# A change to a kernel

A Trainium2 kernel in raw Bass. Each change is traced through the code before it is run; then its result is given, and at the end why.

## The inputs

From the reference program:

~~~python
kernel_name = 'mk_recurrent_d2_jaxref_r8_d0f701'
~~~

The reference program's inputs, by name, type and shape:

~~~text
L0_attn_q: float32 [2, 1024, 256]
L0_attn_Wq: float32 [256, 2048]
L0_attn_bq: float32 [2048]
L0_attn_Wk: float32 [256, 128]
L0_attn_bk: float32 [128]
L0_attn_Wv: float32 [256, 128]
L0_attn_bv: float32 [128]
L0_attn_Wo: float32 [2048, 256]
L0_attn_bo: float32 [256]
L0_ffn_router_weight: float32 [64, 256]
L0_ffn_e_bias: float32 [64]
L0_ffn_w_gate: float32 [64, 256, 88]
L0_ffn_w_up: float32 [64, 256, 88]
L0_ffn_w_down: float32 [64, 88, 256]
L0_ffn_sh_gate: float32 [256, 88]
L0_ffn_sh_up: float32 [256, 88]
L0_ffn_sh_down: float32 [88, 256]
L1_attn_weight_qkv: float32 [384, 256]
L1_attn_weight_proj: float32 [256, 256]
L1_ffn_w_fc: float32 [1024, 256]
L1_ffn_w_proj: float32 [256, 1024]
~~~

## The kernel

This version passes the check below. Parts that the changes do not touch are left out, as marked.

~~~python
from contextlib import ExitStack
import concourse.bass as bass
from concourse import mybir
F32 = mybir.dt.float32
F16 = mybir.dt.float16
I32 = mybir.dt.int32
ACT = mybir.ActivationFunctionType
ALU = mybir.AluOpType
AX = mybir.AxisListType
P = 128
BATCH, SEQ, D = 2, 1024, 256
NTOK = BATCH * SEQ
NT = NTOK // P
KH = D // P
HQ, DH = 16, 128
NE, FF, TOPK, GROUPS, TOPG = 64, 88, 8, 8, 4
PER_G = NE // GROUPS
CAP = 128
ROUTE_SCALE = 2.5
NH1, NKV1, HD1 = 16, 4, 16
REP1 = NH1 // NKV1
GS1 = (REP1 + 2) * HD1
QKV1 = NKV1 * GS1
FF1 = 4 * D
QB = 128.0
EPS_LN, EPS_Q = 1e-5, 1e-6
SA, SB = 8, 16
GE = 16
NGE = NE // GE
BIG, SENTINEL = 3.0e38, -3.0e38
SKIP = 1.0e6
XR = 8
WG = 2
WR = 5
YS = 4
EARLY = 1
LATE = 4
STEPS = 4
BESIDE = (NT - EARLY - LATE) * STEPS
POOL_T0 = 10
SUM_AT, TERN_AT = 18, (22, 30, 38, 46)
SC = 4
NP = NT // 2
GT = 2
PREP = 11
ORDER = [p + NP * i for p in range(NP) for i in range(2)]
def beside(n):
    done, now = n * BESIDE // NE, (n + 1) * BESIDE // NE
    return (EARLY + done // STEPS, done % STEPS) if now > done else None
GATE_AT = (4, 6, 8)
MOMENTS_AT = (12, 14)
LATE_STEPS = [(i, step) for i in range(NT - LATE, NT) for step in range(STEPS)]
NEWTON, ROW_STEPS = 11, 8
RSQRT_SEED = 1597463007.0
WSCALE = 256.0
def build(nc, q, Wk, bk, Wv, bv, Wo, bo, rw, eb, wg, wu, wd, sg, su, sd, wqkv, wpo, wfc, wpj, out):
    x_v = q.rearrange("b (t p) d -> p (b t) d", p=P)
    out_v = out.rearrange("b (t p) d -> p (b t) d", p=P)
    tok_d = nc.dram_tensor("tok_d", (NTOK + P, D + NE), F32, kind="Internal").ap()
    acc_d = [nc.dram_tensor(f"acc_d{i}", (NTOK + P, D), F32, kind="Internal").ap() for i in range(2)]
    slot_d = nc.dram_tensor("slot_d", (NE * CAP,), F32, kind="Internal").ap()
    tok_v = tok_d.rearrange("(t p) d -> p t d", p=P)
    acc_v = [a.rearrange("(t p) d -> p t d", p=P) for a in acc_d]
    with ExitStack() as ctx:
        def sb(name, shape, dt=F32):
            return ctx.enter_context(nc.sbuf_tensor(name, shape, dt))
        def sem(name):
            return ctx.enter_context(nc.semaphore(name))
        two = [ctx.enter_context(nc.psum_tensor(f"two{i}", [P, 1024], F32)) for i in range(4)]
        def bk_(i):
            return two[i // 2][:, (i % 2) * 512:(i % 2) * 512 + 512]
        x = sb("x", [P, NT, D])
        xn = sb("xn", [P, NT, D])
        kT = sb("kT", [P, NTOK])
        vT = sb("vT", [P, NTOK])
        v = sb("v", [P, NT, DH])
        wfcT = sb("wfcT", [P, KH, FF1], F16)
        wpjT = sb("wpjT", [P, FF1 // P, D], F16)
        wqT_hi = sb("wqT_hi", [P, KH, QKV1], F16)
        wqT_lo = sb("wqT_lo", [P, KH, QKV1], F16)
        wpoT = sb("wpoT", [P, KH, D])
        WoS = sb("WoS", [P, D])
        rwT = sb("rwT", [P, KH, NE])
        sgu = sb("sgu", [P, 2, KH, FF])
        sdn = sb("sdn", [FF, D])
        bkc = sb("bkc", [P, 1])
        bks = sb("bks", [P, 1])
        bvc = sb("bvc", [P, 1])
        bo_b = sb("bo_b", [P, D])
        eb_b = sb("eb_b", [P, NE])
        ident = sb("ident", [P, P])
        ident16 = sb("ident16", [P, P], F16)
        ones = sb("ones", [P, P])
        ones16 = sb("ones16", [P, P], F16)
        before16 = sb("before16", [P, P], F16)
        tid_i = sb("tid_i", [P, NT], I32)
        tid = sb("tid", [P, NT])
        trash_i = sb("trash_i", [P, 1], I32)
        trash = sb("trash", [P, 1])
        diag = sb("diag", [P, GE])
        st = sb("st", [P, NT, 6])
        mv = sb("mv", [P, NT, 2])
        rstd = sb("rstd", [P, NT])
        gsum = sb("gsum", [P, 2])
        gwv = sb("gwv", [P, 2])
        thr = sb("thr", [P, 2])
        nthr = sb("nthr", [P, 2])
        gsp = sb("gsp", [P, NT, 12])
        gr = sb("gr", [P, NT, 12])
        mx8 = sb("mx8", [P, NT, 8])
        rep8 = sb("rep8", [P, NT, 8])
        gmask = sb("gmask", [P, NT, GROUPS])
        den = sb("den", [P, NT])
        rden = sb("rden", [P, NT])
        empty = sb("empty", [P, NE])
        slotR = sb("slotR", [P, NGE * SB])
        slotE = sb("slotE", [NE, CAP])
        idxE = sb("idxE", [P, NE], I32)
        nmax = sb("nmax", [P, NT])
        rsum = sb("rsum", [P, NT])
        rinv = sb("rinv", [P, NT])
        A = sb("A", [P, 8192])
        xT = A[:, 0:4096].rearrange("p (t k n) -> p t k n", t=NT, k=KH)
        Wo_s = A[:, 4096:8192].rearrange("p (h n) -> p h n", h=HQ)
        sh_t, sh_a = A[0:FF, 6144:6656], A[0:FF, 6656:7168]
        sh_h = [A[0:FF, 7168 + 512 * i:7680 + 512 * i] for i in range(2)]
        probs = [A[:, 1024 * i:1024 * i + 1024] for i in range(2)]
        probT = [A[:, 2048 + 1024 * i:3072 + 1024 * i].rearrange("p (i j) -> p i j", i=8) for i in range(2)]
        s0 = A[:, 4096:8192].rearrange("p (t d) -> p t d", t=NT)
        F = sb("F", [P, 15104])
        def f_te(i):
            return F[:, 1024 * i:1024 * i + 1024].rearrange("p (t e) -> p t e", t=NT)
        s_sig, s_sc, s_masked, s_rep, s_sel, s_w = f_te(0), f_te(1), f_te(4), f_te(5), f_te(6), f_te(7)
        t_hi1 = F[:, 2048:2560].rearrange("p (g j) -> p g j", j=4)
        t_lo1 = F[:, 2560:3072].rearrange("p (g j) -> p g j", j=4)
        t_hi2, t_m2, t_l2, t_lo2 = [F[:, 3072 + 256 * i:3328 + 256 * i].rearrange("p (g j) -> p g j", j=2)
                                    for i in range(4)]
        t_hi3, t_m3, t_l3, t_lo3 = [F[:, 4096 + 128 * i:4224 + 128 * i].rearrange("p (g j) -> p g j", j=1)
                                    for i in range(4)]
        pos_i, b_i, a_i = f_te(2).bitcast(I32), f_te(3).bitcast(I32), f_te(4).bitcast(I32)
        rw_s = F[0:NE, 5120:5120 + D]
        Wk_s, Wv_s = [F[:, 6144 + 256 * i:6400 + 256 * i].rearrange("p (k n) -> p k n", k=KH) for i in range(2)]
        H = F[:, 8192:10752].bitcast(F16)
        sel16 = H[:, 0:1024].rearrange("p (e t) -> p e t", t=NT)
        cum16 = H[:, 1024:2048].rearrange("p (e t) -> p e t", t=NT)
        keep16 = H[:, 2048:3072].rearrange("p (e t) -> p e t", t=NT)
        a16 = H[:, 3072:4096].rearrange("p (t e) -> p t e", t=NT)
        b16 = H[:, 4096:5120].rearrange("p (t e) -> p t e", t=NT)
        slot_m = F[:, 0:1024].rearrange("p (g e) -> p g e", e=GE)
        hot_a = F[:, 10752:14848].bitcast(F16).rearrange("p (t e a) -> p t e a", t=NT, a=SA)
        wfc_s = F[:, 0:2048].rearrange("p (c d) -> p c d", c=FF1 // P)
        wpj_s = F[:, 2048:4096].rearrange("p (c d) -> p c d", c=KH)
        wqkv_s = F[:, 4096:4864].rearrange("p (c d) -> p c d", c=QKV1 // P)
        wpo_s = F[:, 4864:5376].rearrange("p (c d) -> p c d", c=KH)
        tern_tmp = F[:, 8704:10752]
        acc1 = F[:, 10752:14848].rearrange("p (t d) -> p t d", t=NT)
        oT = [F[:, 14848 + 128 * i:14976 + 128 * i] for i in range(2)]
        at = [0]
        def l1(n):
            at[0] += n
            assert at[0] <= 10752, at
            return F[:, at[0] - n:at[0]]
        hiT = [l1(512).bitcast(F16) for _ in range(2)]
        loT = [l1(512).bitcast(F16) for _ in range(2)]
        hi16 = [l1(512).bitcast(F16) for _ in range(GT)]
        lo16 = [l1(512).bitcast(F16) for _ in range(GT)]
        xq = [l1(GT * D).rearrange("p (q d) -> p q d", q=GT) for _ in range(2)]
        qT_hi = l1(GT * D // 2).bitcast(F16).rearrange("p (q k n) -> p q k n", q=GT, k=KH)
        qT_lo = l1(GT * D // 2).bitcast(F16).rearrange("p (q k n) -> p q k n", q=GT, k=KH)
        s1 = [l1(GT * D).rearrange("p (q d) -> p q d", q=GT) for _ in range(2)]
        qkv1 = [l1(QKV1).rearrange("p (g c) -> p g c", c=GS1) for _ in range(2)]
        kv0 = [l1(NKV1 * 2 * HD1).rearrange("p (g c) -> p g c", c=2 * HD1) for _ in range(2)]
        pr = l1(D).rearrange("p (g r d) -> p g r d", r=REP1, d=HD1)
        dk, dv, hv, mid = [l1(NKV1 * HD1).rearrange("p (g d) -> p g d", d=HD1) for _ in range(4)]
        att = l1(GT * D).rearrange("p (s n) -> p s n", s=2)
        tg = [l1(GT * D).rearrange("p (s d) -> p s d", s=2) for _ in range(2)]
        tz = l1(GT * D).rearrange("p (q d) -> p q d", q=GT)
        zu = l1(GT * D).rearrange("p (q d) -> p q d", q=GT)
        W = sb("W", [P, 8192])
        hot_b = W[:, :].bitcast(F16).rearrange("p (b t e) -> p b t e", b=SB, t=NT)
        ring = [W[:, 1216 * r:1216 * r + 1216] for r in range(3)] + [F[:, 5376 + 1216 * r:6592 + 1216 * r] for r in range(2)]
        wgu = [w[:, 0:704].rearrange("p (e m k f) -> p e m k f", e=WG, m=2, k=KH) for w in ring]
        wdn = [w[0:FF, 704:1216].rearrange("p (e n) -> p e n", e=WG) for w in ring]
        xg = [W[:, 3648 + 320 * r:3968 + 320 * r] for r in range(7)] + [F[:, 7808:8128]]
        xgT = [W[:, 5888 + 256 * r:6144 + 256 * r].rearrange("p (k n) -> p k n", k=KH) for r in range(2)]
        hT = [W[0:FF, 6400 + 128 * r:6528 + 128 * r] for r in range(2)]
        eth = [W[:, 6656 + 128 * r:6656 + 128 * r + FF] for r in range(2)]
        h = [W[:, 6912 + 128 * r:6912 + 128 * r + FF] for r in range(2)]
        gu = [bk_(6 + r)[:, 0:2 * FF] for r in range(2)]
        hT_bank = [bk_(6 + r)[0:FF, 256:256 + CAP] for r in range(2)]
        ysb = [W[:, 7168 + 256 * r:7424 + 256 * r] for r in range(YS)]
        hid = [W[:, 2048 * i:2048 * i + 2048].rearrange("p (q f) -> p q f", q=GT) for i in range(2)]
        sq = [W[:, 4096 + FF1 * i:4096 + FF1 * i + FF1] for i in range(GT)]
        attT = W[:, 6144:6144 + GT * D].rearrange("p (s k n) -> p s k n", s=2, k=KH)
        st1 = sb("st1", [P, GT, 6])
        mv1 = sb("mv1", [P, GT, 2])
        amax, qscale, hsum, nmean, ssq, hscale, hbias, tmpc = [
            sb(n, [P, GT]) for n in ("amax", "qscale", "hsum", "nmean", "ssq", "hscale", "hbias", "tmpc")]
        kvscale, fcscale, zhalf = [[sb(f"{n}{i}", [P, GT]) for i in range(2)] for n in ("kvscale", "fcscale", "zhalf")]
        gwc = sb("gwc", [P, 2])
        nv, ny, nt2 = [sb(n, [P, 4 * GT]) for n in ("nv", "ny", "nt2")]
        ni = sb("ni", [P, 4 * GT], I32)
        dif, td = [sb(n, [P, NH1]) for n in ("dif", "td")]
        ld_x = [sem(f"ld_x{c}") for c in range(4)]
        ld_w0 = sem("ld_w0")
        ld_w1 = sem("ld_w1")
        ld_wo = sem("ld_wo")
        ld_w2 = sem("ld_w2")
        ld_sh = sem("ld_sh")
        ld_e = [sem(f"ld_e{r}") for r in range(WR)]
        consts = sem("consts")
        pool_seq = sem("pool_seq")
        wos_done = sem("wos_done")
        dve = sem("dve_seq")
        act = sem("act_seq")
        ln1_var, ln1_std, xn_ready, xn_stored, w_ready, w_stored = [sem(n) for n in (
            "ln1_var", "ln1_std", "xn_ready", "xn_stored", "w_ready", "w_stored")]
        rwT_ps, rwT_ready, xT_ps, xT_ready, logits_ps, tanh_ready, bks_ready = [sem(n) for n in (
            "rwT_ps", "rwT_ready", "xT_ps", "xT_ready", "logits_ps", "tanh_ready", "bks_ready")]
        kv_ps, kv_ready, vt_ps, v_ready, gsum_ready, gw_ps, gw_ready, tern_ready, prep_ps, prep_ready, prep_lo = [sem(n) for n in (
            "kv_ps", "kv_ready", "vt_ps", "v_ready", "gsum_ready", "gw_ps", "gw_ready", "tern_ready", "prep_ps", "prep_ready", "prep_lo")]
        sel_ready, pos_ps, hot_a_ready, tid_ready, hot_ready, slot_ps, slotR_ready, slot_out, slot_in, idx_ps, idxE_ready = [
            sem(n) for n in ("sel_ready", "pos_ps", "hot_a_ready", "tid_ready", "hot_ready", "slot_ps", "slotR_ready", "slot_out", "slot_in",
                             "idx_ps", "idxE_ready")]
        sgu_ps, stanh_ready, shT_ready, sdn_ps, sy_ready, acc_init = [sem(n) for n in (
            "sgu_ps", "stanh_ready", "shT_ready", "sdn_ps", "sy_ready", "acc_init")]
        xg_ld = [sem(f"xg_ld{r}") for r in range(XR)]
        xgT_ps, xgT_ready, gu_ps, gtanh_ready, h_ready, hT_ps, hT_ready, y_ps, y_ready = [sem(n) for n in (
            "xgT_ps", "xgT_ready", "gu_ps", "gtanh_ready", "h_ready", "hT_ps", "hT_ready", "y_ps", "y_ready")]
        y_added = [sem(f"y_added{i}") for i in range(2)]
        acc_ld = [sem(f"acc_ld{i}") for i in range(NP)]
        sc_ps, nmax_ready, probs_ready, pT_ps, pT_act, pT_dve, o_ps, oT_ready, wo_ps, s0_ready = [sem(n) for n in (
            "sc_ps", "nmax_ready", "probs_ready", "pT_ps", "pT_act", "pT_dve", "o_ps", "oT_ready", "wo_ps", "s0_ready")]
        acc_ready, gate_ready, silu_ready, x1_ready, xq_ready, qT_ps, qT_hi_ready, qT_lo_ready = [sem(n) for n in (
            "acc_ready", "gate_ready", "silu_ready", "x1_ready", "xq_ready", "qT_ps", "qT_hi_ready", "qT_lo_ready")]
        scale_ready, qkv_ps, qkv_ready, prod_ready, dif_ready, td_ready, att0_ready, att_ready, attT_ps, attT_ready, s1_ps, s1_ready = [
            sem(n) for n in ("scale_ready", "qkv_ps", "qkv_ready", "prod_ready", "dif_ready", "td_ready", "att0_ready",
                             "att_ready", "attT_ps",
                             "attT_ready", "s1_ps", "s1_ready")]
        fc_ps, gelu_ready, nmean_ready, sq_ready, zhalf_ready, hi_ready, lo_ready, hT1_ps, hT1_ready = [
            sem(n) for n in ("fc_ps", "gelu_ready", "nmean_ready", "sq_ready", "zhalf_ready",
                             "hi_ready", "lo_ready", "hT1_ps", "hT1_ready")]
        z_ps, ztanh_ready, zu_ready, out_ready, out_stored = [sem(n) for n in (
            "z_ps", "ztanh_ready", "zu_ready", "out_ready", "out_stored")]
        def pair(a, p):
            return a.rearrange("p (s i) d -> p s i d", s=2)[:, :, p, :]
        def heads(a):
            return a.unsqueeze(2).to_broadcast([P, NKV1, REP1, HD1])
        att_h = [att[:, s_, :].rearrange("p (g r d) -> p g r d", r=REP1, d=HD1) for s_ in range(2)]
        block = ctx.enter_context(nc.Block())
        @block.sync
        def _(sp):
            for c in range(4):
                sp.dma_start(x[:, 4 * c:4 * c + 4, :], x_v[:, 4 * c:4 * c + 4, :]).then_inc(ld_x[c], 16)
            sp.dma_start(rw_s, rw).then_inc(ld_w0, 16)
            sp.dma_start(eb_b[:, :], eb.rearrange("(a n) -> a n", a=1).to_broadcast([P, NE])).then_inc(ld_w0, 16)
            for dst, src in ((Wk_s, Wk), (Wv_s, Wv)):
                sp.dma_start(dst[:, :, :], src.rearrange("(p k) n -> p k n", k=KH)).then_inc(ld_w0, 16)
            for dst, src in ((bkc, bk), (bvc, bv)):
                sp.dma_start(dst[:, :], src.rearrange("(p a) -> p a", a=1)).then_inc(ld_w0, 16)
            sp.dma_start(Wo_s, Wo.rearrange("(h p) n -> p h n", p=P)).then_inc(ld_wo, 16)
            for m, src in enumerate((sg, su)):
                sp.dma_start(sgu[:, m, :, :], src.rearrange("(p k) f -> p k f", k=KH)).then_inc(ld_sh, 16)
            sp.dma_start(sdn[:, :], sd).then_inc(ld_sh, 16)
            sp.dma_start(bo_b[:, :], bo.rearrange("(a n) -> a n", a=1).to_broadcast([P, D])).then_inc(ld_sh, 16)
            for c in range(4):
                sp.wait_ge(xn_ready, 4 * c + 4)
                sp.dma_start(tok_v[:, 4 * c:4 * c + 4, 0:D], xn[:, 4 * c:4 * c + 4, :]).then_inc(xn_stored, 16)
            sp.wait_ge(xn_ready, NT)
            sp.dma_start(tok_d[NTOK:NTOK + P, 0:D], xn[:, 0, :]).then_inc(xn_stored, 16)
            sp.wait_ge(w_ready, 1)
            sp.dma_start(tok_v[:, 0:NT, D:D + NE], s_w).then_inc(w_stored, 16)
            sp.dma_start(tok_d[NTOK:NTOK + P, D:D + NE], s_w[:, 0, :]).then_inc(w_stored, 16)
            def load_experts(g):
                r, e = g % WR, g * WG
                for m, src in enumerate((wg, wu)):
                    sp.dma_start(wgu[r][:, :, m, :, :].rearrange("p e k f -> p e (k f)"),
                                 src[e:e + WG].rearrange("e (p k) f -> p e (k f)", k=KH)).then_inc(ld_e[r], 16)
                sp.dma_start(wdn[r], wd[e:e + WG].rearrange("e f n -> f e n")).then_inc(ld_e[r], 16)
            sp.wait_ge(slot_ps, 1)
            load_experts(0)
            sp.wait_ge(slotR_ready, 1)
            sp.dma_start(slot_d.rearrange("(g p b) -> p g b", p=P, b=SB),
                         slotR[:, :].rearrange("p (g b) -> p g b", b=SB)).then_inc(slot_out, 16)
            sp.wait_ge(slot_out, 16)
            sp.dma_start(slotE[:, :], slot_d.rearrange("(e s) -> e s", s=CAP)).then_inc(slot_in, 16)
            sp.wait_ge(w_stored, 32)
            for g in range(1, WR):
                load_experts(g)
            for g in range(WR, NE // WG):
                sp.wait_ge(y_ps, WG * (g - WR + 1))
                load_experts(g)
                if 1 <= g - WR <= 4:
                    m, c = divmod(g - WR - 1, 2)
                    cs = slice((4, 1)[m] * c, (4, 1)[m] * (c + 1))
                    sp.dma_start((wfc_s, wpj_s)[m][:, cs, :],
                                 (wfc, wpj)[m].rearrange("(c p) d -> p c d", p=P)[:, cs, :]).then_inc(ld_w1, 16)
                if g - WR == 5:
                    sp.dma_start(wqkv_s, wqkv.rearrange("(c p) d -> p c d", p=P)).then_inc(ld_w2, 16)
                    sp.dma_start(wpo_s, wpo.rearrange("(c p) d -> p c d", p=P)).then_inc(ld_w2, 16)
            for i in range(2):
                sp.wait_ge(y_added[i], 16 * (NE // 2))
            for p in range(NP):
                for a, dst in zip(acc_v, (xn, acc1)):
                    sp.dma_start(pair(dst, p), a[:, 0:NT, :].rearrange("p (s i) d -> p s i d", s=2)[:, :, p, :])\
                        .then_inc(acc_ld[p], 16)
            for p in range(NP):
                for q_ in range(GT):
                    t = p + NP * q_
                    sp.wait_ge(out_ready, GT * p + q_ + 1)
                    sp.dma_start(out_v[:, t, :], x[:, t, :]).then_inc(out_stored, 16)
            sp.wait_ge(out_stored, 16 * NT)
        @block.gpsimd
        def _(pool):
            step = [0]
            def then(ins):
                step[0] += 1
                ins.then_inc(pool_seq, 1)
                pool.wait_ge(pool_seq, step[0])
            then(pool.memset(ident[:, :], 0.0))
            then(pool.affine_select(out=ident[:, :], in_=ident[:, :], compare_op=ALU.not_equal, fill=1.0,
                                    base=0, pattern=[[-1, P]], channel_multiplier=1))
            then(pool.tensor_copy(ident16[:, :], ident[:, :]))
            then(pool.memset(ones[:, :], 1.0))
            then(pool.memset(ones16[:, :], 1.0))
            then(pool.memset(before16[:, :], 0.0))
            then(pool.affine_select(out=before16[:, :], in_=before16[:, :], compare_op=ALU.is_gt, fill=-1.0,
# ... lines 328 to 349 left out
            def gather(n):
                if n >= XR:
                    pool.wait_ge(y_ready, n - XR + 1)
                pool.indirect_dma_start(out=xg[n % XR], out_offset=None, in_=tok_d[:, :],
                                        in_offset=bass.IndirectOffsetOnAxis(ap=idxE[:, n:n + 1], axis=0))\
                    .then_inc(xg_ld[n % XR], 16)
# ... lines 356 to 365 left out
            for n in range(NE):
# ... lines 367 to 371 left out
                pool.indirect_dma_start(out=acc_d[n % 2][:, :],
                                        out_offset=bass.IndirectOffsetOnAxis(ap=idxE[:, n:n + 1], axis=0),
                                        in_=ysb[n % YS], in_offset=None, compute_op=ALU.add)\
                    .then_inc(y_added[n % 2], 16)
            def total(p):
                pool.wait_ge(acc_ld[p], 32)
                pool.tensor_tensor(pair(xn, p), pair(xn, p), pair(acc1, p), ALU.add).then_inc(acc_ready, 1)
            def add_gated(p):
                pool.wait_ge(silu_ready, p + 1)
                pool.wait_ge(s0_ready, 2 * p + 2)
                then(pool.tensor_tensor(tg[p % 2], tg[p % 2], pair(s0, p), ALU.mult))
                pool.tensor_tensor(pair(x, p), pair(x, p), tg[p % 2], ALU.add).then_inc(x1_ready, 1)
            def score_products(p):
# ... lines 385 to 391 left out
                then(pool.tensor_tensor(dv, new[:, :, GS1 - HD1:GS1], old[:, :, HD1:2 * HD1], ALU.subtract))
                then(pool.tensor_scalar(hv, dv, 0.5, None, ALU.mult))
                then(pool.tensor_tensor(mid, hv, old[:, :, HD1:2 * HD1], ALU.add))
            def attend(p):
                pool.wait_ge(td_ready, p + 1)
                if p:
                    pool.wait_ge(attT_ps, p)
                then(pool.tensor_tensor(att_h[1], heads(hv), td[:, :].rearrange("p (g r) -> p g r", r=REP1).unsqueeze(3)
                                        .to_broadcast([P, NKV1, REP1, HD1]), ALU.mult))
                pool.tensor_tensor(att_h[1], att_h[1], heads(mid), ALU.add).then_inc(att_ready, 1)
            def low(n):
                pool.wait_ge(hi_ready, n + 1)
                pool.tensor_tensor(lo16[n % GT], hid[n // GT % 2][:, n % GT, :], hi16[n % GT], ALU.subtract)\
                    .then_inc(lo_ready, 1)
            def finish(n):
                q_, t = n % GT, n // GT + NP * (n % GT)
                pool.wait_ge(zu_ready, n + 1)
                pool.wait_ge(s1_ready, n // GT + 1)
                then(pool.tensor_tensor(zu[:, q_, :], zu[:, q_, :], s1[n // GT % 2][:, q_, :], ALU.mult))
                pool.tensor_tensor(x[:, t, :], x[:, t, :], zu[:, q_, :], ALU.add).then_inc(out_ready, 1)
# ... lines 412 to 432 left out
        def _(sc):
            step = [0]
            def then(ins):
                step[0] += 1
                ins.then_inc(act, 1)
                sc.wait_ge(act, step[0])
            def root(c):
                sc.wait_ge(ln1_var, c + 1)
                sc.activation(rstd[:, 4 * c:4 * c + 4], rstd[:, 4 * c:4 * c + 4], ACT.Sqrt).then_inc(ln1_std, 1)
# ... lines 442 to 455 left out
            def take_v(c):
                sc.wait_ge(vt_ps, c + 1)
                sc.activation(v[:, 4 * c:4 * c + 4, :], bk_(c % 2).rearrange("p (t d) -> p t d", t=4), ACT.Copy)\
                    .then_inc(v_ready, 1)
# ... lines 460 to 471 left out
            def shared_gate(c):
                sc.wait_ge(sgu_ps, c + 1)
                if c >= 1:
                    sc.wait_ge(shT_ready, c)
                sc.activation(sh_t, bk_(0)[0:FF, :], ACT.Tanh, scale=0.5).then_inc(stanh_ready, 1)
# ... lines 477 to 493 left out
            def exps(t):
                sc.wait_ge(nmax_ready, t + 1)
                if t >= 2:
                    sc.wait_ge(pT_ps, 2 * (t - 1))
                sc.activation(probs[t % 2], two[2][:, :], ACT.Exp, bias=nmax[:, t:t + 1], scale=1.0,
                              accum_out=rsum[:, t:t + 1]).then_inc(probs_ready, 1)
# ... lines 500 to 538 left out
            def turn(n):
                sc.wait_ge(xgT_ps, n + 1)
                if n >= 2:
                    sc.wait_ge(gu_ps, n - 1)
                sc.activation(xgT[n % 2], bk_(2)[:, 0:D].rearrange("p (k n) -> p k n", k=KH), ACT.Copy)\
                    .then_inc(xgT_ready, 1)
            def take_h(n):
                sc.wait_ge(hT_ps, n + 1)
                if n >= 2:
                    sc.wait_ge(y_ps, n - 1)
                sc.activation(hT[n % 2], hT_bank[n % 2], ACT.Copy).then_inc(hT_ready, 1)
# ... lines 550 to 571 left out
            def gate(p):
                sc.wait_ge(acc_ready, p + 1)
                if p >= 2:
                    sc.wait_ge(x1_ready, p - 1)
                sc.activation(tg[p % 2], pair(xn, p), ACT.Tanh, scale=0.5).then_inc(gate_ready, 1)
            def high_q(p):
                sc.wait_ge(qT_ps, p + 1)
                if p:
                    sc.wait_ge(fc_ps, GT * p)
                sc.activation(qT_hi, bk_(0).rearrange("p (q k n) -> p q k n", q=GT, k=KH), ACT.Copy).then_inc(qT_hi_ready, 1)
            def take_qkv(p):
                sc.wait_ge(scale_ready, 2 * p + 2)
                sc.wait_ge(qkv_ps, p + 1)
                if p >= 2:
                    sc.wait_ge(att_ready, p - 1)
                sc.activation(qkv1[p % 2], bk_(1)[:, 0:QKV1].rearrange("p (g c) -> p g c", g=NKV1), ACT.Copy,
                              scale=kvscale[p % 2][:, 1:2]).then_inc(qkv_ready, 1)
                sc.activation(kv0[p % 2], bk_(1)[:, QKV1:512].rearrange("p (g c) -> p g c", g=NKV1), ACT.Copy,
                              scale=kvscale[p % 2][:, 0:1]).then_inc(qkv_ready, 1)
            def gelu(n):
                q_ = n % GT
                sc.wait_ge(scale_ready, 2 * (n // GT) + 2)
                sc.wait_ge(fc_ps, n + 1)
                if n >= 2 * GT:
                    sc.wait_ge(lo_ready, n - 2 * GT + 1)
                sc.activation(hid[n // GT % 2][:, q_, :], two[1][:, :], ACT.Gelu, scale=fcscale[n // GT % 2][:, q_:q_ + 1],
                              accum_out=hsum[:, q_:q_ + 1]).then_inc(gelu_ready, 1)
            def square(n):
                q_ = n % GT
                sc.wait_ge(nmean_ready, n // GT + 1)
                sc.activation(sq[q_], hid[n // GT % 2][:, q_, :], ACT.Square, bias=nmean[:, q_:q_ + 1], scale=1.0,
                              accum_out=ssq[:, q_:q_ + 1]).then_inc(sq_ready, 1)
            def take_hT(n):
                sc.wait_ge(hT1_ps, n + 1)
                if n >= 2:
                    sc.wait_ge(z_ps, n - 1)
                sc.activation(hiT[n % 2], bk_(4).bitcast(F16), ACT.Copy).then_inc(hT1_ready, 1)
                sc.activation(loT[n % 2], bk_(5).bitcast(F16), ACT.Copy).then_inc(hT1_ready, 1)
            def own_value(p):
                if p:
                    sc.wait_ge(attT_ps, p)
                sc.activation(att_h[0], heads(kv0[p % 2][:, :, HD1:2 * HD1]), ACT.Copy).then_inc(att0_ready, 1)
            def half_tanh(p):
                sc.wait_ge(dif_ready, p + 1)
                sc.activation(td[:, :], dif[:, :], ACT.Tanh, scale=0.5 / HD1 ** 0.5).then_inc(td_ready, 1)
            def take_attT(p):
                sc.wait_ge(attT_ps, p + 1)
                sc.activation(attT, bk_(6).rearrange("p (s k n) -> p s k n", s=2, k=KH), ACT.Copy).then_inc(attT_ready, 1)
            def take_s1(p):
                sc.wait_ge(s1_ps, p + 1)
                if p >= 2:
                    sc.wait_ge(out_ready, GT * (p - 1))
                sc.wait_ge(zhalf_ready, p + 1)
                for q_ in range(GT):
                    ins = sc.activation(s1[p % 2][:, q_, :], bk_(6)[:, D * q_:D * q_ + D], ACT.Copy,
                                        scale=zhalf[p % 2][:, q_:q_ + 1])
                ins.then_inc(s1_ready, 1)
            def gate2(p):
                sc.wait_ge(z_ps, GT * p + GT)
                for q_ in range(GT):
                    sc.activation(tz[:, q_, :], bk_(7)[:, D * q_:D * q_ + D], ACT.Tanh, scale=zhalf[p % 2][:, q_:q_ + 1])\
                        .then_inc(ztanh_ready, 1)
# ... lines 634 to 643 left out
            gelu(1)
            for q_ in range(GT):
                square(q_)
            for p in range(NP + 2):
                if p < NP:
                    own_value(p)
                    half_tanh(p)
                if 1 <= p <= NP:
                    take_s1(p - 1)
                if p >= 2:
                    gate2(p - 2)
                if p + 1 < NP:
                    take_qkv(p + 1)
                if p + 3 < NP:
                    gate(p + 3)
                if p + 1 < NP:
                    gelu(GT * (p + 1))
                if 1 <= p <= NP:
                    take_hT(GT * (p - 1))
                if p + 1 < NP:
                    gelu(GT * (p + 1) + 1)
                if p + 2 < NP:
                    high_q(p + 2)
                if p < NP:
                    take_attT(p)
                if 1 <= p <= NP:
                    take_hT(GT * (p - 1) + 1)
                if p < NP:
                    for q_ in range(GT):
                        if p + 1 < NP:
                            square(GT * (p + 1) + q_)
        @block.vector
        def _(ve):
            step = [0]
            def mark(ins):
                step[0] += 1
                ins.then_inc(dve, 1)
                return step[0]
            def then(ins):
                ve.wait_ge(dve, mark(ins))
            def centre(c):
                cols = slice(4 * c, 4 * c + 4)
                ve.wait_ge(ln1_std, c + 1)
                then(ve.reciprocal(rstd[:, cols], rstd[:, cols]))
                for t in range(4 * c, 4 * c + 4):
                    ve.tensor_scalar(xn[:, t, :], x[:, t, :], mv[:, t, 0:1], rstd[:, t:t + 1], ALU.subtract, ALU.mult)\
                        .then_inc(xn_ready, 1)
            for c in range(4):
                ve.wait_ge(ld_x[c], 16)
                for t in range(4 * c, 4 * c + 4):
                    last = mark(ve.bn_stats(st[:, t, :], x[:, t, :]))
                ve.wait_ge(dve, last)
                for t in range(4 * c, 4 * c + 4):
                    last = mark(ve.bn_aggr(mv[:, t, :], st[:, t, :]))
                ve.wait_ge(dve, last)
                ve.tensor_scalar(rstd[:, 4 * c:4 * c + 4], mv[:, 4 * c:4 * c + 4, 1], EPS_LN, None, ALU.add).then_inc(ln1_var, 1)
                if c:
                    centre(c - 1)
            centre(3)
            ve.wait_ge(ld_w0, 6 * 16)
            ve.tensor_scalar(bks[:, :], bkc[:, :], 1.0 / DH, None, ALU.mult).then_inc(bks_ready, 1)
            def shared_product(c):
                ve.wait_ge(stanh_ready, c + 1)
                then(ve.scalar_tensor_tensor(out=sh_a, in0=sh_t, scalar=1.0, in1=bk_(0)[0:FF, :], op0=ALU.add, op1=ALU.mult))
                if c >= 2:
                    ve.wait_ge(sdn_ps, 2 * (c - 1))
                ve.tensor_tensor(sh_h[c % 2], sh_a, bk_(1)[0:FF, :], ALU.mult).then_inc(shT_ready, 1)
            def flat(a):
                return a.rearrange("p t e -> p (t e)")
            ve.wait_ge(tanh_ready, 2)
            then(ve.tensor_scalar(flat(s_sig), flat(s_sig), 0.5, 0.5, ALU.mult, ALU.add))
            then(ve.tensor_tensor(s_sc, s_sig, eb_b[:, :].unsqueeze(1).to_broadcast([P, NT, NE]), ALU.add))
            sc_g = flat(s_sc).rearrange("p (g j) -> p g j", j=PER_G)
            mark(ve.tensor_tensor(t_hi1, sc_g[:, :, 0:4], sc_g[:, :, 4:8], ALU.max))
            then(ve.tensor_tensor(t_lo1, sc_g[:, :, 0:4], sc_g[:, :, 4:8], ALU.min))
            mark(ve.tensor_tensor(t_hi2, t_hi1[:, :, 0:2], t_hi1[:, :, 2:4], ALU.max))
            mark(ve.tensor_tensor(t_m2, t_hi1[:, :, 0:2], t_hi1[:, :, 2:4], ALU.min))
            then(ve.tensor_tensor(t_l2, t_lo1[:, :, 0:2], t_lo1[:, :, 2:4], ALU.max))
            then(ve.tensor_tensor(t_lo2, t_m2, t_l2, ALU.max))
            mark(ve.tensor_tensor(t_hi3, t_hi2[:, :, 0:1], t_hi2[:, :, 1:2], ALU.max))
            mark(ve.tensor_tensor(t_m3, t_hi2[:, :, 0:1], t_hi2[:, :, 1:2], ALU.min))
            then(ve.tensor_tensor(t_l3, t_lo2[:, :, 0:1], t_lo2[:, :, 1:2], ALU.max))
            then(ve.tensor_tensor(t_lo3, t_m3, t_l3, ALU.max))
            ve.wait_ge(consts, 1)
            then(ve.tensor_tensor(gsp[:, :, 0:GROUPS], t_hi3.rearrange("p (t g) j -> p t (g j)", t=NT),
                                  t_lo3.rearrange("p (t g) j -> p t (g j)", t=NT), ALU.add))
            for t in range(NT):
                last = mark(ve.max(mx8[:, t, :], gsp[:, t, 0:GROUPS]))
            ve.wait_ge(dve, last)
            then(ve.tensor_copy(rep8[:, :, 0:TOPG], mx8[:, :, 0:TOPG]))
            for t in range(NT):
                last = mark(ve.match_replace(gr[:, t, :], rep8[:, t, :], gsp[:, t, :], BIG))
            ve.wait_ge(dve, last)
            then(ve.tensor_scalar(gmask[:, :, :], gr[:, :, 0:GROUPS], BIG / 2, None, ALU.is_ge))
            then(ve.tensor_tensor(flat(s_masked).rearrange("p (g j) -> p g j", j=PER_G), sc_g,
                                  gmask[:, :, :].rearrange("p t g -> p (t g)").unsqueeze(2)
                                  .to_broadcast([P, NT * GROUPS, PER_G]), ALU.mult))
            then(ve.tensor_scalar(flat(s_masked), flat(s_masked), 0.0, None, ALU.add))
            for t in range(NT):
                last = mark(ve.max(mx8[:, t, :], s_masked[:, t, :]))
            ve.wait_ge(dve, last)
            for t in range(NT):
                last = mark(ve.match_replace(s_rep[:, t, :], mx8[:, t, :], s_masked[:, t, :], BIG))
            ve.wait_ge(dve, last)
            then(ve.tensor_scalar(sel16, s_rep.rearrange("p t e -> p e t"), BIG / 2, None, ALU.is_ge))
            ve.tensor_tensor_scan(cum16.rearrange("p e t -> p (e t)"), keep16.rearrange("p e t -> p (e t)"),
                                  sel16.rearrange("p e t -> p (e t)"), 0.0, ALU.mult, ALU.add).then_inc(sel_ready, 1)
            ve.wait_ge(kv_ready, 8)
            then(ve.tensor_scalar(flat(s_sel), flat(s_rep), BIG / 2, None, ALU.is_ge))
            shared_product(0)
            ve.wait_ge(pos_ps, 1)
            pos = two[3][:, :].rearrange("p (e t) -> p t e", t=NT)
            mark(ve.tensor_copy(pos_i, pos))
            then(ve.scalar_tensor_tensor(out=s_sel, in0=pos, scalar=float(CAP), in1=s_sel, op0=ALU.is_lt,
                                         op1=ALU.mult))
            mark(ve.tensor_scalar(flat(a_i), flat(pos_i), 4, None, ALU.logical_shift_right))
            then(ve.tensor_scalar(flat(b_i), flat(pos_i), SB - 1, None, ALU.bitwise_and))
            mark(ve.scalar_tensor_tensor(out=a16, in0=s_sel, scalar=-128.0, in1=a_i, op0=ALU.mult, op1=ALU.add))
            then(ve.tensor_copy(b16, b_i))
            def top(t):
                ve.wait_ge(sc_ps, t + 1)
                ve.tensor_reduce(nmax[:, t:t + 1], two[2][:, :], AX.X, ALU.max, negate=True).then_inc(nmax_ready, 1)
            def take_projected(t):
                ve.wait_ge(wo_ps, t + 1)
                ve.scalar_tensor_tensor(out=s0[:, ORDER[t], :], in0=bk_(1)[:, 0:D], scalar=rinv[:, t:t + 1], in1=bo_b[:, :],
                                        op0=ALU.mult, op1=ALU.add).then_inc(s0_ready, 1)
            def attention_step(t, step):
                if step == 0 and t:
                    take_projected(t - 1)
                elif step == 1 and t + 1 < NT:
                    top(t + 1)
                elif step == 2:
                    ve.wait_ge(pT_ps, 2 * t + 2)
                    if t >= 2:
                        ve.wait_ge(o_ps, t - 1)
                    ve.tensor_copy(probT[t % 2][:, 4:8, :], bk_(0).rearrange("p (i j) -> p i j", i=4)).then_inc(pT_dve, 1)
                elif step == 3:
                    ve.wait_ge(probs_ready, t + 1)
                    then(ve.tensor_scalar(rsum[:, t:t + 1], rsum[:, t:t + 1], 2.0, None, ALU.mult))
                    then(ve.reciprocal(rinv[:, t:t + 1], rsum[:, t:t + 1]))
            for a in range(SA):
                ins = ve.tensor_scalar(hot_a[:, :, :, a], a16, float(a - 128), None, ALU.is_equal)
            ins.then_inc(hot_a_ready, 1)
            shared_product(1)
            for b in range(SB):
                ins = ve.tensor_scalar(flat(hot_b[:, b, :, :]), flat(b16), float(b), None, ALU.is_equal)
            ins.then_inc(hot_ready, 1)
            shared_product(2)
            then(ve.scalar_tensor_tensor(out=s_w, in0=s_rep, scalar=BIG / 2, in1=s_sig, op0=ALU.is_ge, op1=ALU.mult))
            then(ve.tensor_reduce(den[:, :], s_w, AX.X, ALU.add))
            then(ve.tensor_scalar(den[:, :], den[:, :], 1e-20, None, ALU.add))
            then(ve.reciprocal(rden[:, :], den[:, :]))
            then(ve.tensor_scalar(rden[:, :], rden[:, :], ROUTE_SCALE, None, ALU.mult))
            ve.tensor_tensor(s_w, s_w, rden[:, :].unsqueeze(2).to_broadcast([P, NT, NE]), ALU.mult).then_inc(w_ready, 1)
            ve.wait_ge(ld_sh, 4 * 16)
            then(ve.tensor_scalar(bo_b[:, :], bo_b[:, :], 0.5, None, ALU.mult))
            top(0)
            ve.wait_ge(slot_ps, 1)
            then(ve.tensor_tensor(slot_m, two[3][:, :].rearrange("p (g e) -> p g e", e=GE),
                                  diag[:, :].unsqueeze(1).to_broadcast([P, NGE * SB, GE]), ALU.mult))
            ve.tensor_reduce(slotR[:, :], slot_m, AX.X, ALU.add).then_inc(slotR_ready, 1)
            shared_product(3)
            ve.wait_ge(idx_ps, 1)
            then(ve.tensor_scalar(empty[:, :], bk_(6)[:, 0:NE], 0.5, trash[:, 0:1], ALU.is_lt, ALU.mult))
            then(ve.tensor_tensor(empty[:, :], empty[:, :], bk_(6)[:, 0:NE], ALU.add))
            ve.tensor_scalar(idxE[:, :], empty[:, :], -1.0, None, ALU.add).then_inc(idxE_ready, 1)
            for t in range(EARLY):
                for step_ in range(STEPS):
                    attention_step(t, step_)
            def put(n):
                ve.wait_ge(y_ps, n + 1)
                if n >= YS:
                    ve.wait_ge(y_added[n % 2], 16 * (n // 2 - 1))
                ve.tensor_scalar(ysb[n % YS], bk_(3)[:, 0:D], xg[n % XR][:, D + n:D + n + 1], 0.5, ALU.mult, ALU.mult)\
                    .then_inc(y_ready, 1)
            def thresholds():
                ve.wait_ge(gw_ready, 1)
                mark(ve.tensor_scalar(gwc[:, 0:1], gwv[:, 0:1], 1.0 / QB, None, ALU.mult))
                mark(ve.tensor_scalar(gwc[:, 1:2], gwv[:, 1:2], 0.5 / QB, None, ALU.mult))
                then(ve.tensor_scalar(thr[:, :], gwv[:, :], EPS_Q, 0.5, ALU.add, ALU.mult))
                then(ve.tensor_scalar(nthr[:, :], thr[:, :], -1.0, None, ALU.mult))
            def ternarise(m, c):
                w = (wfc_s, wpj_s)[m].rearrange("p c d -> p (c d)")[:, FF1 * c:FF1 * c + FF1]
                then(ve.tensor_scalar(tern_tmp[:, 0:FF1], w, nthr[:, m:m + 1], None, ALU.is_lt))
                ve.scalar_tensor_tensor(out=w, in0=w, scalar=thr[:, m:m + 1], in1=tern_tmp[:, 0:FF1], op0=ALU.is_gt,
                                        op1=ALU.subtract).then_inc(tern_ready, 1)
                ve.wait_ge(tern_ready, 2 * m + c + 1)
            for n in range(NE):
                ve.wait_ge(gtanh_ready, n + 1)
                if n >= 2:
                    ve.wait_ge(hT_ps, n - 1)
                then(ve.scalar_tensor_tensor(out=h[n % 2], in0=eth[n % 2], scalar=1.0, in1=gu[n % 2][:, 0:FF],
                                             op0=ALU.add, op1=ALU.mult))
                ve.tensor_tensor(h[n % 2], h[n % 2], gu[n % 2][:, FF:2 * FF], ALU.mult).then_inc(h_ready, 1)
                if n >= 2:
                    put(n - 2)
                if beside(n):
                    attention_step(*beside(n))
                if n == SUM_AT + 2:
                    thresholds()
                if n in TERN_AT:
                    ternarise(*divmod(TERN_AT.index(n), 2))
            for n in range(NE - 2, NE):
                put(n)
            def low_weights(j):
                ve.wait_ge(prep_ready, 10 + j)
                ve.scalar_tensor_tensor(out=wqT_lo[:, j, :], in0=bk_(2 + (9 + j) % 2)[:, 0:QKV1], scalar=WSCALE,
                                        in1=wqT_hi[:, j, :], op0=ALU.mult, op1=ALU.subtract).then_inc(prep_lo, 1)
            newton_at = [0]
            def newton(k, cols):
                v, y, t_, i_ = nv[:, cols], ny[:, cols], nt2[:, cols], ni[:, cols]
                if k:
                    ve.wait_ge(dve, newton_at[0])
                if k == 0:
                    ins = ve.tensor_scalar(i_, v.bitcast(I32), 1, None, ALU.logical_shift_right)
                elif k == 1:
                    ins = ve.tensor_scalar(y.bitcast(I32), i_, -1.0, RSQRT_SEED, ALU.mult, ALU.add)
                elif k % 3 == 2:
                    ins = ve.tensor_tensor(t_, y, y, ALU.mult)
                elif k % 3 == 0:
                    ins = ve.scalar_tensor_tensor(out=t_, in0=t_, scalar=-0.5, in1=v, op0=ALU.mult, op1=ALU.mult)
                else:
                    ins = ve.scalar_tensor_tensor(out=y, in0=t_, scalar=1.5, in1=y, op0=ALU.add, op1=ALU.mult)
                newton_at[0] = mark(ins)
            def silu(p):
                ve.wait_ge(gate_ready, p + 1)
                ve.scalar_tensor_tensor(out=tg[p % 2], in0=tg[p % 2], scalar=1.0, in1=pair(xn, p), op0=ALU.add, op1=ALU.mult)\
                    .then_inc(silu_ready, 1)
            def moments(p):
                ve.wait_ge(x1_ready, p + 1)
                for q_ in range(GT):
                    last = mark(ve.bn_stats(st1[:, q_, :], x[:, p + NP * q_, :]))
                ve.wait_ge(dve, last)
                for q_ in range(GT):
                    last = mark(ve.bn_aggr(mv1[:, q_, :], st1[:, q_, :]))
                ve.wait_ge(dve, last)
                var = mv1[:, :, 1]
                mark(ve.tensor_scalar(nv[:, 0:GT], var, EPS_LN, None, ALU.add))
                then(ve.tensor_scalar(nv[:, GT:2 * GT], var, 1.0 + EPS_Q, EPS_Q * EPS_LN, ALU.mult, ALU.add))
            row_at = [0]
            def quantise(k, p):
# ... lines 885 to 890 left out
                if k < 2:
                    ins = ve.tensor_scalar(xp[:, k, :], x[:, p + NP * k, :], mv1[:, k, 0:1], None, ALU.subtract)
                elif k == 2:
                    ins = ve.tensor_reduce(amax[:, :], xp, AX.X, ALU.max, apply_absolute_value=True)
                elif k == 3:
                    ins = ve.reciprocal(qscale[:, :], amax[:, :])
                elif k == 4:
                    ins = ve.tensor_scalar(qscale[:, :], qscale[:, :], QB, None, ALU.mult)
                elif k < 7:
                    q_ = k - 5
                    ins = ve.tensor_scalar(xp[:, q_, :], xp[:, q_, :], qscale[:, q_:q_ + 1], QB, ALU.mult, ALU.min)
                else:
                    ve.tensor_scalar(xp, xp, -QB, None, ALU.max).then_inc(xq_ready, 1)
                    return
                row_at[0] = mark(ins)
            def scales_and_rows(p, cols):
                for k in range(NEWTON):
                    newton(k, cols)
                    if k < ROW_STEPS and p < NP:
                        quantise(k, p)
                    elif ROW_STEPS <= k < ROW_STEPS + GT and 4 <= p:
                        silu2(GT * (p - 4) + k - ROW_STEPS)
                ve.wait_ge(dve, newton_at[0])
            def product_scales(p):
                if p >= 2:
                    ve.wait_ge(qkv_ready, 2 * (p - 1))
                    ve.wait_ge(gelu_ready, GT * (p - 1))
                ve.scalar_tensor_tensor(out=kvscale[p % 2][:, :], in0=amax[:, :], scalar=1.0 / (QB * WSCALE),
                                        in1=ny[:, 0:GT], op0=ALU.mult, op1=ALU.mult).then_inc(scale_ready, 1)
                ve.scalar_tensor_tensor(out=fcscale[p % 2][:, :], in0=amax[:, :], scalar=gwc[:, 0:1], in1=ny[:, GT:2 * GT],
                                        op0=ALU.mult, op1=ALU.mult).then_inc(scale_ready, 1)
            def low_q(p):
                ve.wait_ge(qT_hi_ready, p + 1)
                ve.tensor_tensor(qT_lo, bk_(0).rearrange("p (q k n) -> p q k n", q=GT, k=KH), qT_hi, ALU.subtract)\
                    .then_inc(qT_lo_ready, 1)
            def score_difference(p):
                ve.wait_ge(prod_ready, p + 1)
                ve.tensor_reduce(dif[:, :].rearrange("p (g r) -> p g r", r=REP1), pr, AX.X, ALU.add).then_inc(dif_ready, 1)
            def means(p):
                ve.wait_ge(gelu_ready, GT * p + GT)
                ve.wait_ge(dve, step[0])
                ve.tensor_scalar(nmean[:, :], hsum[:, :], -1.0 / FF1, None, ALU.mult).then_inc(nmean_ready, 1)
            def spreads(p):
                for q_ in range(GT):
                    ve.wait_ge(sq_ready, GT * p + q_ + 1)
                    mark(ve.tensor_reduce(nv[:, 3 * GT + q_:3 * GT + q_ + 1], sq[q_], AX.X, ALU.max))
                then(ve.tensor_scalar(nv[:, 2 * GT:3 * GT], ssq[:, :], 1.0 / FF1, EPS_Q, ALU.mult, ALU.add))
            def hidden_scales(p):
                mark(ve.tensor_scalar(hscale[:, :], ny[:, 3 * GT:], QB, None, ALU.mult))
                got = mark(ve.tensor_tensor(tmpc[:, :], nv[:, 3 * GT:], ny[:, 3 * GT:], ALU.mult))
                ve.wait_ge(dve, got - 1)
                mark(ve.tensor_tensor(hbias[:, :], hscale[:, :], nmean[:, :], ALU.mult))
                ve.wait_ge(dve, got)
                if p >= 2:
# ... lines 945 to 948 left out
            def quantise_hidden(p):
                rows = [hid[p % 2][:, q_, :] for q_ in range(GT)]
                ve.wait_ge(dve, step[0])
                for q_, h in enumerate(rows):
                    last = mark(ve.tensor_scalar(h, h, hscale[:, q_:q_ + 1], hbias[:, q_:q_ + 1], ALU.mult, ALU.add))
                ve.wait_ge(dve, last)
                for h in rows:
                    last = mark(ve.tensor_scalar(h, h, QB, -QB, ALU.min, ALU.max))
                if p:
                    ve.wait_ge(hT1_ps, GT * p)
# ... lines 959 to 961 left out
            def silu2(n):
                p, q_ = n // GT, n % GT
                ve.wait_ge(ztanh_ready, GT * p + GT)
                if p:
                    ve.wait_ge(out_ready, GT * (p - 1) + q_ + 1)
                ve.scalar_tensor_tensor(out=zu[:, q_, :], in0=tz[:, q_, :], scalar=1.0, in1=bk_(7)[:, D * q_:D * q_ + D],
                                        op0=ALU.add, op1=ALU.mult).then_inc(zu_ready, 1)
            for k, (t, step_) in enumerate(LATE_STEPS):
# ... lines 970 to 972 left out
                if k == PREP:
                    for j in range(2):
                        low_weights(j)
                if k in MOMENTS_AT:
                    p = MOMENTS_AT.index(k)
                    moments(p)
                    scales_and_rows(p, slice(0, 2 * GT))
# ... lines 980 to 1013 left out
            def logits(t):
                pe.wait_ge(xT_ready, t + 1)
                for k in range(KH):
                    ins = pe.matmul(bk_(2 + t // 8)[:, NE * (t % 8):NE * (t % 8) + NE], xT[:, t, k, :], rwT[:, k, :],
                                    start=(k == 0), stop=(k == KH - 1))
                if t % 8 == 7:
                    ins.then_inc(logits_ps, 1)
# ... lines 1021 to 1033 left out
            def turn_v(c):
                pe.wait_ge(kv_ready, 2 * c + 2)
                if c >= 2:
                    pe.wait_ge(v_ready, c - 1)
                for t in range(4):
                    at = P * (4 * c + t)
                    ins = pe.transpose(bk_(c % 2)[:, P * t:P * t + P], vT[:, at:at + P], ident[:, :])
                ins.then_inc(vt_ps, 1)
# ... lines 1042 to 1054 left out
            def shared_up(c):
                if c:
                    pe.wait_ge(shT_ready, c)
                for m in range(2):
                    for k in range(KH):
                        ins = pe.matmul(bk_(m)[0:FF, :], sgu[:, m, k, :], xT[:, SC * c:SC * c + SC, k, :], start=(k == 0),
                                        stop=(k == KH - 1))
                ins.then_inc(sgu_ps, 1)
# ... lines 1063 to 1089 left out
            def score(t):
                if t:
                    pe.wait_ge(probs_ready, t)
                for h in range(2):
                    at = (ORDER[t] // NP) * SEQ + 512 * h
                    rows = slice(P * ORDER[t], P * ORDER[t] + P)
                    ins = pe.matmul(two[2][:, 512 * h:512 * h + 512], vT[:, rows], kT[:, at:at + 512],
                                    start=True, stop=True)
                ins.then_inc(sc_ps, 1)
# ... lines 1099 to 1108 left out
            def project0(t):
                pe.wait_ge(oT_ready, t + 1)
                pe.matmul(bk_(1)[:, 0:D], oT[t % 2], WoS[:, :], start=True, stop=True).then_inc(wo_ps, 1)
# ... lines 1112 to 1146 left out
            def turn(n):
                pe.wait_ge(xg_ld[n % XR], 16 * (n // XR + 1))
                if n:
                    pe.wait_ge(xgT_ready, n)
                for k in range(KH):
                    ins = pe.transpose(bk_(2)[:, P * k:P * k + P],
                                       xg[n % XR][:, 0:D].rearrange("p (n k) -> p k n", k=KH)[:, k, :], ident[:, :])
                ins.then_inc(xgT_ps, 1)
# ... lines 1155 to 1164 left out
            def turn_h(n):
                pe.wait_ge(h_ready, n + 1)
                pe.transpose(hT_bank[n % 2], h[n % 2], ident[:, :]).then_inc(hT_ps, 1)
            def down(n):
                pe.wait_ge(hT_ready, n + 1)
                if n:
                    pe.wait_ge(y_ready, n)
                pe.matmul(bk_(3)[:, 0:D], hT[n % 2], wdn[(n // WG) % WR][:, n % WG, :], start=True, stop=True)\
                    .then_inc(y_ps, 1)
# ... lines 1174 to 1241 left out
            def fc(n):
                if n:
                    pe.wait_ge(gelu_ready, n)
                for h in range(2):
                    for i, (k, part) in enumerate((k, part) for k in range(KH) for part in (qT_hi, qT_lo)):
                        ins = pe.matmul(bk_(2 + h), part[:, n % GT, k, :], wfcT[:, k, 512 * h:512 * h + 512],
                                        start=(i == 0), stop=(i == 3))
                ins.then_inc(fc_ps, 1)
# ... lines 1250 to 1259 left out
            def project(p):
                pe.wait_ge(attT_ready, p + 1)
                for s_ in range(2):
                    for k in range(KH):
                        ins = pe.matmul(bk_(6)[:, D * s_:D * s_ + D], attT[:, s_, k, :], wpoT[:, k, :],
                                        start=(k == 0), stop=(k == KH - 1))
                ins.then_inc(s1_ps, 1)
# ... lines 1267 to 1313 left out
_INS = ["L0_attn_q", "L0_attn_Wk", "L0_attn_bk", "L0_attn_Wv", "L0_attn_bv", "L0_attn_Wo", "L0_attn_bo",
        "L0_ffn_router_weight", "L0_ffn_e_bias", "L0_ffn_w_gate", "L0_ffn_w_up", "L0_ffn_w_down", "L0_ffn_sh_gate",
        "L0_ffn_sh_up", "L0_ffn_sh_down", "L1_attn_weight_qkv", "L1_attn_weight_proj", "L1_ffn_w_fc", "L1_ffn_w_proj"]
def kernel(**inputs):
# ... lines 1318 to 1323 left out
    for name in _INS:
        a = _np.ascontiguousarray(inputs[name])
        arrays[f"in_{name}"] = a
        args.append(nc.dram_tensor(f"in_{name}", a.shape, _mybir.dt.from_np(a.dtype), kind="ExternalInput").ap())
    out = nc.dram_tensor("out_0", (BATCH, SEQ, D), F32, kind="ExternalOutput").ap()
# ... lines 1329 to 1332 left out
~~~

## The check

Each version is built for the chip and then run in the instruction-level simulator with its race detector on. The run must end, and the outputs must be finite and agree with the reference within bounds. A version can fail by a data race, a semaphore race, a deadlock, NaN or inf, wrong values, a read of memory that it has not written, or a refusal by the build. The simulator fills memory that was never written with NaN and refuses most reads of bytes that still belong to an earlier tile.

## Change 1, to the kernel above

~~~diff
--- before.py
+++ after.py
@@ -48,7 +48,7 @@
     done, now = n * BESIDE // NE, (n + 1) * BESIDE // NE
     return (EARLY + done // STEPS, done % STEPS) if now > done else None
 GATE_AT = (4, 6, 8)
-MOMENTS_AT = (12, 14)
+MOMENTS_AT = (8, 11)
 LATE_STEPS = [(i, step) for i in range(NT - LATE, NT) for step in range(STEPS)]
 NEWTON, ROW_STEPS = 11, 8
 RSQRT_SEED = 1597463007.0
~~~

### Trace

1. The diff has one hunk: `MOMENTS_AT = (12, 14)` becomes `(8, 11)`. On the vector queue, `moments(0)` and `scales_and_rows(0, ...)` move from late step k=12 to k=8, and pair 1 moves from 14 to 11. Buffers that these calls write: `st1`, `mv1`, `nv`, `ny`, `nt2`, `ni`, `amax`, `qscale`, `xq[0]`, `xq[1]`. Semaphores of these calls: `x1_ready`, `dve`, `xq_ready`. No shape or pool allocation changes.

2. Loop positions. `LATE_STEPS` has 4*4 = 16 entries, k=0..15. k=8 is tile NT-2, step 0, and k=11 is tile NT-2, step 3. Within a trip the printed order is `if k == PREP` (low_weights), then `if k in MOMENTS_AT`. Lines 970 to 972 are left out; GATE_AT names 4, 6 and 8 for the gates.

3. Could `ve.wait_ge(x1_ready, p + 1)` now hang? `x1_ready` 1 needs `add_gated(0)`: `silu_ready` >= 1 and `s0_ready` >= 2. The s0 tiles follow ORDER, so pair 0 is the first two projections, long past by k=8. `silu_ready` 1 needs `gate_ready` 1, which rests on `total(0)` and `acc_ld[0]`. `gate(2)` itself waits `x1_ready` >= 1, so if silu(2) sits at k=8 ahead of moments, the wait is already met. For pair 1, `x1_ready` 2 needs silu(1), gate index 6, five trips earlier. The Pool and ACT top-level orders are left out, but no printed line makes these waits depend on a later vector step.

4. Small scratch. `nv[:, 0:2*GT]`, `ny` and `mv1` are written and read on the vector queue with `dve` waits between newton steps. `amax` of pair 0 must be consumed by `product_scales(0)` before pair 1 overwrites it. That call is in left-out lines, but the pair order 0 then 1 is unchanged, and `kvscale[p % 2]` has two copies. No new overlap shows here.

5. Where does `xq` lie? Running `l1`: hiT 2*512 reaches 1024, loT 2048, hi16 3072, lo16 4096. So `xq[0]` = F[4096:4608] and `xq[1]` = F[4608:5120]. The same columns are declared as `wqkv_s = F[:, 4096:4864]` and `wpo_s = F[:, 4864:5376]`. `xq[0]` therefore lies wholly on the staged qkv weights.

6. Who still reads `wqkv_s`? The prepared weights come out of PSUM in turn. Eight groups of four 128-blocks cover wfc and wpj (16 + 16 blocks), one group covers wpo (4 blocks), and two groups of three cover wqkv (6 blocks). That makes 11 groups, equal to PREP. `low_weights(j)` agrees: it waits `prep_ready, 10 + j` and reads `bk_(2 + (9 + j) % 2)[:, 0:QKV1]`, so groups 9 and 10 are wqkv. The body of prepare is left out, but the only source of these weights on chip is `wqkv_s`.

7. What orders `xq` writes after those reads? In the version before the change, k=12 follows k=11, where the vector queue waits `prep_ready` >= 10 and then 11. An 11th group in PSUM and copied means every transpose from F[4096:5376] is done. That wait covered both pairs.

8. After the change, pair 1 at k=11 runs after both low_weights calls in the same trip, so `xq[1]` is still covered. Pair 0 at k=8 runs three trips ahead of the wait. `quantise(0, 0)` and `quantise(1, 0)` write `xp[:, k, :]` with no printed `prep_ready` wait in front.

9. Does another wait close it? `x1_ready` >= 1 comes from Pool and says nothing about groups 9 and 10 of the PE preparations. The step at k=8 would be `take_projected`, waiting `wo_ps`, which tells only how far PE has got with earlier matmuls. With PREP = 11 as the trip after the last group, groups 9 and 10 plausibly fall at trips 9 and 10, after the vector write. Lines 885 to 890 of quantise are left out and could hold a wait; for the old placement none was needed. The engines run independently and synchronise only through semaphores, as the Trainium skill's architecture overview states.

10. Effect: vector writes to F[4096:4608] meet PE transposes of `wqkv_s` unordered. If the write lands first, the qkv weights become LN rows and values are wrong as well, but the detector sees the unordered pair first.

11. Weighing: the hang suspicion has no printed support, and pair 1 stays covered. The lost `prep_ready` ordering for `xq[0]` over `wqkv_s` is the fault, subject to the left-out lines. The forecast is a data race in SBUF.

Verdict before the run: it fails with a data race (chance of passing: 10 in 100).

### Result

The version failed with a data race.

~~~text
RaceCondition: Single-core race (core 0)
WRITE(F) without proper synchronization with prior op READ(F) which is PE instruction #893, but this WRITE is only synchronized with PE instructions through #892.
Prior Instruction I-5778 :  PE Matmult wait:S[prep_ready]>=8 out=[dt.float32@two1_set+512:[[1024, 128], [1, 128]]] in=[dt.float32@ident_set:[[128, 128], [1, 128]], dt.float32@F_set+4096:[[15104, 128], [1, 128]]] start_tensor_calc=True stop_tensor_calc=True is_transpose=True tile_size=(128, 128) tile_position=(0, 0) 
Current Instruction I-3395 : DVE TensorScalarPtr out=[dt.float32@F_set+4096:[[15104, 128], [1, 256]]] in=[dt.float32@x_set:[[4096, 128], [1, 256]], dt.float32@mv1_set:[[4, 128], [1, 1]]] op0=AluOpType.subtract reverse0=False op1=AluOpType.bypass reverse1=False apply_transpose=False is_tensor_scalar_addr=False is_scalar_tensor_tensor=False is_tensor_tensor_scan=False negate_second_output=False  update:S[dve_seq]++1
~~~

## Trying a fix

Step 8 found it: I-3395 is `quantise(0, 0)` writing `xq[0]`, F[4096:4352], while PE instruction #893 transposes `wqkv_s` from F+4096; DVE is ordered only through #892. The early `xq[0]` needs columns already free; a `prep_ready` wait at k=8 could block PE's later preparation.

~~~diff
--- before.py
+++ after.py
@@ -165,8 +165,8 @@
         hi16 = [l1(512).bitcast(F16) for _ in range(GT)]
         lo16 = [l1(512).bitcast(F16) for _ in range(GT)]
-        xq = [l1(GT * D).rearrange("p (q d) -> p q d", q=GT) for _ in range(2)]
+        s1 = [l1(GT * D).rearrange("p (q d) -> p q d", q=GT) for _ in range(2)]
         qT_hi = l1(GT * D // 2).bitcast(F16).rearrange("p (q k n) -> p q k n", q=GT, k=KH)
         qT_lo = l1(GT * D // 2).bitcast(F16).rearrange("p (q k n) -> p q k n", q=GT, k=KH)
-        s1 = [l1(GT * D).rearrange("p (q d) -> p q d", q=GT) for _ in range(2)]
+        xq = [l1(GT * D).rearrange("p (q d) -> p q d", q=GT) for _ in range(2)]
         qkv1 = [l1(QKV1).rearrange("p (g c) -> p g c", c=GS1) for _ in range(2)]
         kv0 = [l1(NKV1 * 2 * HD1).rearrange("p (g c) -> p g c", c=2 * HD1) for _ in range(2)]
~~~

`xq` moves to F[5632:6656], over expert rings whose last reads precede the `y_ps` counts awaited by `put(63)`. `s1` takes F[4096:5120], and `take_s1` waits for `s1_ps`, likely after all preparation. Both hold 1024 columns, so the total stays 10752. `MOMENTS_AT` stays (8, 11). The remaining risk is an early use of scratch or a semaphore order in left-out lines, which the first race could hide; a pass is likelier. Chance of passing: 85 in 100.

The patched version passed the check.

The pass confirms that this layout, with `MOMENTS_AT = (8, 11)` kept, has no race in the simulator; it was not run on a chip. The patch cures the fault: the early write lands on retired expert rings, no wait is added, and the change is kept whole. `s1` now lies on the staged weights, so its writes must come after the preparation reads. The try guessed that order, since the lines that set it are left out; the pass shows that the writes of `s1` are ordered after those reads in the simulator. That a `prep_ready` wait at k=8 could block PE remains a guess at left-out lines.

## Why change 1 failed

A buffer that aliases staged data may be written only after the last read of that data, and a reader on another engine is ordered only through a semaphore. The first half comes from the `l1` layout over `wqkv_s`, the second from the Trainium skill's architecture overview.

Before the change, `ve.wait_ge(prep_ready, 10 + j)` in `low_weights` stood ahead of pair 0 on the vector queue. On a chip nothing holds the early write back until the weights are read, so the qkv weights could be corrupted; not run.

The trace in hindsight. The forecast of the trace was right, by the true cause. Steps 5 to 8 decided it: the `l1` sum that places `xq[0]` on `wqkv_s`, then the lost `prep_ready` wait for pair 0. Recounted, the sum holds: four pairs of 512-column buffers fill 4096 columns, and `xq[0]` starts there.

Step 6 inferred the weight order from group counts because the body of prepare is left out; the message confirms a transpose of those columns in the group it expected. Step 9 called the trips of groups 9 and 10 plausible and left lines 885 to 890 open; the message settles that no wait there ordered this write. Step 3 rested partly on the unseen Pool and ACT orders; the patched version ran to its end with the moments at k=8 and k=11, so neither `x1_ready` wait hangs.

To carry over. When a schedule constant moves work earlier on a queue, list the waits that the work formerly followed on that queue, and check whether its destination aliases a buffer that another engine is still reading, here `xq[0]` over `wqkv_s`.
